# A change to a kernel

A Trainium2 kernel in raw Bass. Each change is traced through the code before it is run; then its result is given, and at the end why.

## The inputs

From the reference program:

~~~python
kernel_name = 'mk_vit_tower_cls_d2_tok_img768_r4_ea8677'
~~~

The reference program's inputs, by name, type and shape:

~~~text
x: float32 [32, 3, 96, 96]
cls_tok: float32 [1, 1, 192]
L0_tok_W: float32 [768, 192]
L0_tok_b: float32 [192]
L0_tok_positions: float32 [1, 192, 14, 14]
L0_tok_cls_embedding: float32 [1, 1, 192]
L0_attn_A_w1: float32 [192, 384]
L0_attn_A_b1: float32 [384]
L0_attn_A_w2: float32 [384, 16]
L0_attn_A_b2: float32 [16]
L0_attn_B_w1: float32 [192, 384]
L0_attn_B_b1: float32 [384]
L0_attn_B_w2: float32 [384, 16]
L0_attn_B_b2: float32 [16]
L0_attn_C_w1: float32 [192, 384]
L0_attn_C_b1: float32 [384]
L0_attn_C_w2: float32 [384, 16]
L0_attn_C_b2: float32 [16]
L0_attn_d_w1: float32 [192, 192]
L0_attn_d_b1: float32 [192]
L0_attn_d_w2: float32 [192, 192]
L0_attn_d_b2: float32 [192]
L0_attn_D_param: float32 [192]
L0_attn_log_dt: float32 [192]
L0_ffn_Wr: float32 [8, 192]
L0_ffn_Wi: float32 [8, 768, 192]
L0_ffn_bi: float32 [8, 768]
L0_ffn_Wo: float32 [8, 192, 768]
L0_ffn_bo: float32 [8, 192]
L1_attn_down_W: float32 [192, 96]
L1_attn_down_b: float32 [96]
L1_attn_up_W: float32 [96, 192]
L1_attn_up_b: float32 [192]
L1_attn_f_in_W: float32 [96, 384]
L1_attn_f_conv_w: float32 [192, 4]
L1_attn_f_conv_b: float32 [192]
L1_attn_f_xproj_W: float32 [192, 56]
L1_attn_f_dt_W: float32 [24, 192]
L1_attn_f_dt_b: float32 [192]
L1_attn_f_A_log: float32 [192, 16]
L1_attn_f_D: float32 [192]
L1_attn_f_out_W: float32 [192, 96]
L1_attn_f_ln_g: float32 [96]
L1_attn_f_ln_b: float32 [96]
L1_attn_b_in_W: float32 [96, 384]
L1_attn_b_conv_w: float32 [192, 4]
L1_attn_b_conv_b: float32 [192]
L1_attn_b_xproj_W: float32 [192, 56]
L1_attn_b_dt_W: float32 [24, 192]
L1_attn_b_dt_b: float32 [192]
L1_attn_b_A_log: float32 [192, 16]
L1_attn_b_D: float32 [192]
L1_attn_b_out_W: float32 [192, 96]
L1_attn_b_ln_g: float32 [96]
L1_attn_b_ln_b: float32 [96]
L1_ffn_router_w: float32 [8, 192]
L1_ffn_router_b: float32 [8]
L1_ffn_expert_w: float32 [8, 192, 192]
L1_ffn_expert_b: float32 [8, 192]
~~~

## The kernel

This version passes the check below. Parts that the changes do not touch are left out, as marked.

~~~python
import numpy as np
import concourse.bass as bass
from concourse import mybir
from contextlib import ExitStack
BATCH, SEQ, D = 32, 38, 192
GROUPS = 4
IMG = BATCH // GROUPS
T = IMG * SEQ
HALF = T // 2
GRID = 6
NP = GRID * GRID
KP, PDIM = 6, 128
DM, DR = 128, 64
PK = T + HALF
NSEQ = PK // SEQ
NS = 16
FB = 128 // NS
QB = 2
MAIN_BLOCKS, FEAT_BLOCKS = DM // FB, D // FB
# ... lines 20 to 25 stand in the diff
BN, RANK = 96, 24
TILES, TW = 3, 102
STARTS = (0, 101, 202)
EPS = 1e-5
A_MIN, A_MAX = 1e-13, 3e22
RESTART = 1e16
PAIRS = GROUPS * TILES * TW * 2
CAP_BLOCKS = -(-GROUPS * TILES * TW // 128)
BLOCKS = (PAIRS + EXPERTS * 127) // 128
assert BLOCKS % 3 == 0
SCATTERS = 16 * (2 * TILES + 1)
M_CHAIN = 17
NBLK = 128
def _layout(widths):
    at, out = 0, {}
    for name, width in widths:
        out[name] = (at, width)
        at += width
    return out, at
PAD = DM + DR + 2 * DR
W128A = [
    ("tok_W", KP * D), ("posm", NP), ("posr", NP), ("tok_b", 2), ("cls_m", 2), ("cls_r", 2),
    ("log_dt", 2), ("log_dtq", FEAT_BLOCKS), ("fAlog", FEAT_BLOCKS), ("bAlog", FEAT_BLOCKS),
    ("m1_w", 1344), ("m1_b", 11), ("m2_w", 9 * NBLK), ("m2_b", 3),
    ("d_b2", 2), ("D0", 2),
]
W128 = [
    ("ident", 128), ("gsum", 128 + MAIN_BLOCKS - 1), ("gsumr", 128 + DR + REST_BLOCKS - 1), ("d_w2", PAD), ("rank", EXPERTS),
    ("r_w", EXPERTS), ("eoff", EXPERTS), ("blk", CAP_BLOCKS), ("below", EXPERTS * EXPERTS), ("bid", BLOCKS), ("tri", TW),
    ("down", BN), ("down_b", 1), ("up", D), ("up_b", 2),
]
for _d in "fb":
    W128 += [(_d + "in_x", PAD), (_d + "in_z", PAD), (_d + "taps", 4 * PAD), (_d + "cb", 2), (_d + "xdt", RANK), (_d + "xb", NBLK), (_d + "xc", NBLK),
             (_d + "xdt_r", RANK), (_d + "xb_r", NBLK), (_d + "xc_r", NBLK), (_d + "dtw", PAD), (_d + "dtb", 2),
             (_d + "Dp", 2), (_d + "out", BN), (_d + "out_r", BN), (_d + "lng", 2)]
W128 += [("er_w", EXPERTS), ("er_b", 1), ("eb", D), ("ew", EXPERTS * D), ("ewp", EXPERTS // 2 * D), ("end", DR)]
ATA, C128A = _layout(W128A)
AT, C128 = _layout(W128)
W64A = [("m1_w", 1344), ("blank", DR)]
# ... lines 65 to 70 left out
    def __init__(self, sem, per_group, start=0):
        self.sem, self.per_group, self.start = sem, per_group, start
    def after(self, g, k):
        return g * self.per_group + (self.start + k)
# ... lines 75 to 78 left out
def vit_tower(nc, x_p, c128a, c64a, c128, c64, ex_m, ex_r, ex_b, out_m, out_r):
    fp32, bf16, i32, u32 = mybir.dt.float32, mybir.dt.bfloat16, mybir.dt.int32, mybir.dt.uint32
    ALU, ACT, AX = mybir.AluOpType, mybir.ActivationFunctionType, mybir.AxisListType
    with ExitStack() as ctx:
        def sb(name, shape, dt=fp32):
            return ctx.enter_context(nc.sbuf_tensor(name, shape, dt))
        def sem(name):
            return ctx.enter_context(nc.semaphore(name))
        def sig(name, per_group):
            return Signal(sem(name), per_group)
        CM = sb("CM", [128, C128])
        CR = sb("CR", [128, C64])
        ones_d = sb("ones_d", [128, 128])
        ones_bn = sb("ones_bn", [BN, BN])
        eps_col = sb("eps_col", [128, 1])
        posb_m = sb("posb_m", [128, NP])
        posb_r = sb("posb_r", [DR, NP])
# ... lines 96 to 98 left out
        WX = sb("WX", [128, 3, FFN + FT * D + FT])
        WXR = sb("WXR", [128, 3, FFN])
        WXB = sb("WXB", [128, 3, D])
        CMA = WX[:, :, :].rearrange("p b n -> p (b n)")[:, 0:C128A]
        CRA = WX[:, :, :].rearrange("p b n -> p (b n)")[:, C128A:C128A + C64A]
        assert C128A + C64A <= 3 * (FFN + FT * D + FT)
        def cm(name, a=0, b=None, p=128, p0=0):
            buf, (at, width) = (CMA, ATA[name]) if name in ATA else (CM, AT[name])
            return buf[p0:p, at + a:at + (width if b is None else b)]
# ... lines 108 to 110 left out
        def halves(name, of=None):
# ... lines 112 to 114 left out
        P, M, Q = Stage(), Stage(), Stage()
# ... lines 116 to 135 left out
        def scan_buffers(s, name):
            s.V = sb(name + "_V", [NBLK, T])
            s.R = sb(name + "_R", [NBLK, T])
            s.DL = sb(name + "_DL", [128, PK])
            s.UP = sb(name + "_UP", [128, PK])
            s.OM = sb(name + "_OM", [128, PK])
            s.WV = sb(name + "_WV", [128, PK])
            s.TM = sb(name + "_TM", [128, PK])
# ... lines 144 to 147 left out
        M.Cm, M.Cr, M.VE, M.RS, M.SQm, M.SQr, M.SQrK = Q.Cm, Q.Cr, Q.VE, Q.RS, Q.SQm, Q.SQr, Q.SQrK
        gate_buffers(M, "m")
        gate_buffers(Q, "q")
        M.ACCK = sb("m_ACC", [128, TILES * D + DR])
        M.ACC = M.ACCK[:, 0:TILES * D].rearrange("p (t n) -> p t n", t=TILES)
# ... lines 153 to 155 left out
        xp = sb("xp", [128, KP, IMG * NP])
# ... lines 157 to 162 left out
        ZS = sb("ZS", [128, PK])
# ... lines 164 to 166 left out
        dAK, BBK = (sb(x, [128, SLOTS * QB * T]) for x in ("dA", "BB"))
        aP = sb("aP", [128, 2, 2, PK])
# ... lines 169 to 179 left out
        dAq, BBq = (x[:, :].rearrange("p (a b t) -> p a b t", a=SLOTS, b=QB) for x in (dAK, BBK))
# ... lines 181 to 191 left out
        ZERO = WXR[:, :, :].rearrange("p b n -> p (b n)")[:, 0:CAP_BLOCKS * EXPERTS * D // 8]
# ... lines 193 to 196 left out
        for s, src, z, ur, gr in ((FW, Q, ZS[:, :], P.Xr, HIDr),
                                  (BW, P, aP[:, 1, 0, :], P.Xm[0:DR, :], HID[0:DR, 2, :])):
            s.DL, s.UP, s.OM, s.WV, s.TM = src.DL, src.UP, src.OM, src.WV, src.TM
# ... lines 200 to 206 left out
        HBm, HBr = HID[:, 0, :], HID[0:DR, 1, :]
        PS = ctx.enter_context(nc.psum_tensor("PS", [128, 8, 512], fp32))
        Y_BANK = (3, 0)
        MEAN_BANK, ROUTE_BANK = 4, 7
        HIDDEN_ORDER = (9, 10, 0, 1, 2, 3, 4, 5, 6, 7, 8)
        HIDDEN_BANKS = (5, 6)
        X_BANK, Z_BANK, L_BANK, Q_BANK, QR_BANK = 6, 5, 5, 7, 4
        AFTER_BANK, BW_BANK = Y_BANK, (1, 2)
        slots_d = nc.dram_tensor("slots_d", [EXPERTS * CAP_BLOCKS * 128, D], fp32, kind="Internal").ap()
        outs_d = nc.dram_tensor("outs_d", [BLOCKS * 128, D], fp32, kind="Internal").ap()
        gates_d = nc.dram_tensor("gates_d", [EXPERTS, T], fp32, kind="Internal").ap()
        rows_d = nc.dram_tensor("rows_d", [2, 2, D, T], fp32, kind="Internal").ap()
        h_md = nc.dram_tensor("h_md", [GROUPS, DM, T], fp32, kind="Internal").ap()
# ... lines 220 to 226 stand in the diff
        s_block = [sem(f"s_block{i}") for i in range(3)]
        s_wide = [sem(f"s_wide{i}") for i in range(3)]
        s_narrow = [sem(f"s_narrow{i}") for i in range(3)]
        out_rows = [sem(f"out_rows{i}") for i in range(3)]
        h_loaded, keep_loaded, gathered = sig("h_loaded", 32), sig("keep_loaded", 16), sig("gathered", 16 * 2 * TILES)
        stored, out_free = sig("stored", 32), sig("out_free", 1)
        negA_bounded, prep_pool, prep_act = sem("negA_bounded"), sem("prep_pool"), sem("prep_act")
        blank = sem("blank")
        BLANKS = 18
        def norm_signals(s, n, count):
            s.ln_mean, s.ln_var = sig(n + "_ln_mean", count), sig(n + "_ln_var", count)
            s.ln_centred, s.ln_squares = sig(n + "_ln_centred", 2 * count), sig(n + "_ln_squares", 2 * count)
            s.ln_log, s.ln_rstd, s.ln_x = sig(n + "_ln_log", count), sig(n + "_ln_rstd", count), sig(n + "_ln_x", count)
        def gate_signals(s, n):
            s.logits_mm, s.logits_ready, s.logits_T = sig(n + "_logits_mm", 1), sig(n + "_logits_ready", 1), sig(n + "_logits_T", 1)
            s.gap_ready, s.ratio_ready = sig(n + "_gap_ready", 1), sig(n + "_ratio_ready", 1)
        norm_signals(P, "p", 1)
        norm_signals(M, "m", 1)
        for s, was in ((L, M), (Q, P)):
            s.ln_mean, s.ln_var, s.ln_centred, s.ln_squares = (later(x) for x in (was.ln_mean, was.ln_var, was.ln_centred, was.ln_squares))
            s.ln_log, s.ln_rstd, s.ln_x = later(was.ln_log), later(was.ln_rstd), later(was.ln_x)
        gate_signals(M, "m")
# ... lines 249 to 255 stand in the diff
        P.rows_written, rows_written = both_passes("rows_written", 96)
        P.landed, landed = zip(*(both_passes(f"landed{i}", 32 * QSTEPS // SLOTS) for i in range(SLOTS)))
        (P.b_times_w, b_times_w), (P.decay_ready, decay_ready) = (both_passes(x, QSTEPS) for x in ("b_times_w", "decay_ready"))
        P.scanned, q_scanned = both_passes("q_scanned", QSTEPS)
        P.product, q_product = both_passes("q_product", QSTEPS)
# ... lines 261 to 267 stand in the diff
        xtok_mm, xtok_copied = sig("xtok_mm", 2), sig("xtok_copied", 2)
        scan_out = sig("scan_out", 1)
        pair_ready, ranks_mm, slots_ready = sig("pair_ready", 1), sig("ranks_mm", 1), sig("slots_ready", 1)
        table, table_ready = sem("table"), sem("table_ready")
        t_mm, xt_copied, wide_mm, gelu_ready = sig("t_mm", 1), sig("xt_copied", 1), sig("wide_mm", 2), sig("gelu_ready", 2)
        narrow_mm, y_copied = sig("narrow_mm", 1), sig("y_copied", 1)
        rows_ready, rows_chain, mixed = sig("rows_ready", 1), sig("rows_chain", 3), sig("mixed", TILES)
        final = Signal(sem("final"), 1, start=1)
        tok_mm = sig("tok_mm", 2)
        hid_mm, hid_ready = sig("hid_mm", 11), sig("hid_ready", 11)
        a_mm, b1_mm, c1_mm = sig("a_mm", 1), sig("b1_mm", 1), sig("c1_mm", 1)
        a_ready, b1_ready, c1_ready = sig("a_ready", 1), sig("b1_ready", 1), sig("c1_ready", 1)
        delta_mm, delta_ready, packed_x = sig("delta_mm", 1), sig("delta_ready", 1), sig("packed_x", 1)
        ap_ready, b_times_a = sig("ap_ready", QSTEPS), sig("b_times_a", QSTEPS)
# ... lines 282 to 295 left out
        def seqs(ap):
            return ap.rearrange("p (s t) -> p s t", t=SEQ)
        PARTS = [(slice(0, 128), slice(0, T), slice(0, T), slice(0, DM)),
                 (slice(0, DR), slice(T, PK), slice(0, HALF), slice(DM, D)),
                 (slice(DR, 128), slice(T, PK), slice(HALF, T), slice(DM, D))]
        MAIN_REST = (slice(0, T), slice(T, PK))
# ... lines 302 to 329 left out
        def landings(k, c):
            return k * (QSTEPS // SLOTS) + c // SLOTS + 1
        def follower(i, p):
            return (i, p + 1) if p < 2 else (i + 1, 0)
        def previous(i, p):
            return (i, p - 1) if p else (i - 1, 2)
        def is_end(b):
            return isinstance(b, int) and b == BLOCKS - 1
        def early(b, n):
            return isinstance(b, int) and b < n
        def is_first(g):
            return isinstance(g, int) and g == 0
        def is_last(g):
            return isinstance(g, int) and g == GROUPS - 1
# ... lines 344 to 350 stand in the diff
                sp.dma_start(CM[:, a:b], c128[:, a:b]).then_inc(s_const[i], 16)
                a, b = SEG64[i], SEG64[i + 1]
# ... lines 353 to 360 stand in the diff
                    sp.dma_start(rows_d[p % 2, kind, 0:DM, :], x[:, 0:T]).then_inc(P.rows_written.sem, 16)
                    sp.dma_start(rows_d[p % 2, kind, DM:D, 0:HALF], x[0:DR, T:PK]).then_inc(P.rows_written.sem, 16)
                    sp.dma_start(rows_d[p % 2, kind, DM:D, HALF:T], x[DR:128, T:PK]).then_inc(P.rows_written.sem, 16)
            def fill_slot(k, c, slot, signal):
                for kind, ring in enumerate((dAq, BBq)):
                    rows, per, j = rows_d[k, kind, 0:DM, :], MAIN_BLOCKS, c * QB
                    if j >= MAIN_BLOCKS:
                        rows, per, j = rows_d[k, kind, DM:D, :], REST_BLOCKS, j - MAIN_BLOCKS
                    rows = rows.rearrange("(i j) t -> i j t", j=per)[:, j:j + QB, :].rearrange("i j t -> i (j t)")
                    sp.dma_start(ring[:, slot].rearrange("p b t -> p (b t)"),
                                 rows.unsqueeze(0).broadcast_to([NS, FB, QB * T])).then_inc(signal.sem, 16)
            def read_first_rows(s, c):
                if s or c >= SLOTS:
                    sp.wait_ge(P.scanned.sem, P.scanned.after(s, c - SLOTS + 1))
                fill_slot(s % 2, c, c % SLOTS, P.landed[c % SLOTS])
            def first(s, p, m):
                if s is not None:
                    sp.wait_ge(P.rows_written.sem, P.rows_written.after(s, 96))
                for c in range(QSTEPS):
                    if c == 5:
                        if m is not None:
                            sp.wait_ge(scan_out.sem, scan_out.after(m, 1))
                            sp.dma_start(h_md[m], M.Hm[:, :]).then_inc(h_stored.sem, 16)
                            sp.dma_start(h_rd[m], M.Hr[:, :]).then_inc(h_stored.sem, 16)
                        if follows(p) is not None:
                            sp.wait_ge(tok_mm.sem, tok_mm.after(p, 2))
                            sp.dma_start(xp[:, :, :], x_p[p + 1]).then_inc(s_x, 16)
                    if c == QSTEPS - 1 and p is not None:
# ... lines 389 to 394 stand in the diff
                return sp.value_load(tab_expert[0:1, bass.ds(b, 1)], min_val=0, max_val=EXPERTS - 1)
            def load_wide(expert, p):
                sp.dma_start(WX[:, p, 0:WI], ex_m[bass.ds(expert, 1), :, 0:WI].rearrange("e p n -> p (e n)")).then_inc(s_wide[p], 16)
                sp.dma_start(WXR[DR:128, p, :], ex_r[bass.ds(expert, 1), :, :].rearrange("e p n -> p (e n)")).then_inc(s_wide[p], 16)
            def load_narrow(expert, p):
                sp.dma_start(WX[:, p, WI:], ex_m[bass.ds(expert, 1), :, WI:].rearrange("e p n -> p (e n)")).then_inc(s_narrow[p], 16)
                sp.dma_start(WXB[:, p, :], ex_b[bass.ds(expert, 1), :, :].rearrange("e p n -> p (e n)").broadcast_to([128, D])).then_inc(s_narrow[p], 16)
            def place_of(b):
                return sp.value_load(tab_rows[0:1, bass.ds(b, 1)], min_val=0, max_val=EXPERTS * CAP_BLOCKS - 1)
            def load_rows(place, p):
                sp.dma_start(XB[:, p, :], slots_d.rearrange("(a r) n -> a r n", r=128)[bass.ds(place, 1), :, :].rearrange("a r n -> r (a n)")).then_inc(s_block[p], 16)
            def load_block(i, p):
                b = 3 * i + p
                place, expert = place_of(b), expert_of(b)
# ... lines 409 to 417 left out
            sp.wait_ge(s_zero, 128)
# ... lines 419 to 448 left out
            def write_rows(g, k):
                sp.wait_ge(Q.w_ready.sem, Q.w_ready.after(g, k + 1))
                for kind, x in enumerate((DIRS[k].DL, DIRS[k].WV)):
                    sp.dma_start(rows_d[k, kind, 0:DM, :], x[:, 0:T]).then_inc(rows_written.sem, 16)
                    sp.dma_start(rows_d[k, kind, DM:D, 0:HALF], x[0:DR, T:PK]).then_inc(rows_written.sem, 16)
                    sp.dma_start(rows_d[k, kind, DM:D, HALF:T], x[DR:128, T:PK]).then_inc(rows_written.sem, 16)
            def rows_there(g, k):
                sp.wait_ge(rows_written.sem, rows_written.after(g, 96 * (k + 1)))
            def read_rows(g, k, c):
                n, slot = k * QSTEPS + c, c % SLOTS
                if n >= SLOTS or not is_first(g):
                    sp.wait_ge(q_scanned.sem, q_scanned.after(g, n - SLOTS + 1))
# ... lines 461 to 502 left out
        def _(pool):
            pool.sem_inc(out_free.sem, 1)
            nc.gpsimd.memset(ones_d[:, :], 1.0 / D)
# ... lines 506 to 511 left out
            def decay_step(s, c):
                slot = c % SLOTS
# ... lines 514 to 528 left out
            def first(s, p, m):
                for c in range(QSTEPS):
# ... lines 531 to 538 left out
                    if m is not None and c == 9:
                        pool.wait_ge(s_zero, 128)
# ... lines 541 to 598 left out
        def _(act):
            act.wait_ge(s_const[0], 64)
# ... lines 601 to 605 left out
            nc.scalar.activation(posb_m[:, :], cm("posm"), ACT.Identity, bias=cm("tok_b", 0, 1))
            nc.scalar.activation(posb_r[:, :], cm("posr", p=DR), ACT.Identity, bias=cm("tok_b", 1, 2, p=DR)).then_inc(prep_act, 1)
# ... lines 608 to 615 left out
            def log_of(s, rows, bank, log):
                nc.scalar.activation(s.VE[0:rows, :], PS[0:rows, bank, 0:T], ACT.Ln, bias=eps_col[0:rows, :]).then_inc(log.sem, 1)
# ... lines 618 to 620 left out
            def both_rstd(p, m):
                parts = [(s, g, bank) for s, g, bank in ((M, m, ROUTE_BANK), (P, p, MEAN_BANK)) if g is not None]
                for s, g, bank in parts:
                    act.wait_ge(s.ln_var.sem, s.ln_var.after(g, 1))
                    nc.scalar.activation(s.VE[:, :], PS[:, bank, 0:T], ACT.Ln, bias=eps_col[:, :]).then_inc(s.ln_log.sem, 1)
# ... lines 626 to 636 left out
            def logits(s, g, bank, bias):
                act.wait_ge(s.logits_mm.sem, s.logits_mm.after(g, 1))
                kw = {} if bias is None else {"bias": bias}
# ... lines 640 to 643 left out
            def hidden(g, first, last):
                for i in range(first, last):
# ... lines 646 to 648 left out
                    nc.scalar.activation(dst, PS[0:rows, HIDDEN_BANKS[i % 2], 0:T], ACT.Silu,
                                         bias=cm("m1_b", j, j + 1, p=rows)).then_inc(hid_ready.sem, 1)
            def inputs(g, k):
                d, s = "fb"[k], DIRS[k]
                act.wait_ge(in_mm.sem, in_mm.after(g, 2 * k + 1))
                nc.scalar.activation(s.ZS, PS[:, Z_BANK, 0:PK], ACT.Silu)
                act.wait_ge(in_mm.sem, in_mm.after(g, 2 * k + 2))
                for h, cols in enumerate(MAIN_REST):
                    nc.scalar.activation(s.UP[:, cols], PS[:, X_BANK, cols], ACT.Silu, bias=cm(d + "cb", h, h + 1))
                nc.scalar.activation(s.URr[:, 0:HALF], PS[0:DR, X_BANK, T:PK], ACT.Silu, bias=cm(d + "cb", 1, 2, p=DR))
                nc.scalar.activation(s.URr[:, HALF:T], PS[DR:128, X_BANK, T:PK], ACT.Silu, bias=cm(d + "cb", 1, 2, p0=DR)).then_inc(u_ready.sem, 1)
# ... lines 660 to 662 left out
            def raw_steps(g, k):
# ... lines 664 to 667 left out
                for h, cols in enumerate(MAIN_REST):
                    nc.scalar.activation(DIRS[k].DL[:, cols], PS[:, Z_BANK, cols], ACT.Identity, bias=cm(d + "dtb", h, h + 1))
                    last = nc.scalar.activation(DIRS[k].TM[:, cols], PS[:, Z_BANK, cols], ACT.Abs, bias=cm(d + "dtb", h, h + 1))
                last.then_inc(dt_raw.sem, 1)
            def step_logs(g, k, out):
# ... lines 673 to 679 left out
                if g is not None:
                    act.wait_ge(exp_dt.sem, exp_dt.after(g, k + 1))
                    if k or not is_first(g):
                        act.wait_ge(Q.w_ready.sem, Q.w_ready.after(g, k))
                    nc.scalar.activation(LZ, s.OM[:, :], ACT.Ln, bias=1.0).then_inc(log_dt_ready.sem, 1)
                if out is not None:
                    power_of(Q, BN, bn_log, bn_rstd, *out)
            def q_decay(g, k, c):
                slot = c % SLOTS
# ... lines 689 to 699 left out
                    q_decay(g + 1, 0, c - QSTEPS)
            def p_decay(g, c):
                if c == 0:
                    act.wait_ge(a_ready.sem, a_ready.after(g, 1))
                if g or c >= EXPS:
                    act.wait_ge(b_times_a.sem, b_times_a.after(g, c - EXPS + 1))
                    act.wait_ge(ap_ready.sem, ap_ready.after(g, c - EXPS + 1))
                for i in range(QB):
                    j = c * QB + i
                    last = nc.scalar.activation(EXq[:, c % EXPS, i, :], AS[g % 2][:, :], ACT.Exp, scale=neg_dtq[:, j:j + 1])
                last.then_inc(P.decay_ready.sem, 1)
            def output(g, k):
                act.wait_ge(out_mm.sem, out_mm.after(g, k + 1))
                nc.scalar.activation(DIRS[k].YT, PS[0:BN, AFTER_BANK[k], 0:T], ACT.Copy).then_inc(out_copied.sem, 1)
# ... lines 714 to 719 stand in the diff
                        p_decay(s, n + AHEAD)
                    elif p is not None and n + AHEAD >= QSTEPS:
                        p_decay(p, n + AHEAD - QSTEPS)
                    if n == 2:
                        if p is not None:
                            squares(P, p, 0)
                        if m is not None:
                            squares(M, m, 0)
                    if n == 3:
                        both_rstd(p, m)
                    if n == 4:
                        if m is not None:
                            logits(M, m, ROUTE_BANK, None)
                        if p is not None:
                            hidden(p, 0, 4)
                    if n == 5 and p is not None:
                        act.wait_ge(P.ln_x.sem, P.ln_x.after(p, 1))
                        if s is not None:
                            act.wait_ge(P.w_ready.sem, P.w_ready.after(s, 1))
# ... lines 739 to 752 stand in the diff
                        if p is not None:
                            act.wait_ge(a_mm.sem, a_mm.after(p, 1))
                            nc.scalar.activation(AS[p % 2][:, :], PS[:, HIDDEN_BANKS[1], 0:T], ACT.Abs, bias=cm("m2_b", 0, 1)).then_inc(a_ready.sem, 1)
                            act.wait_ge(b1_mm.sem, b1_mm.after(p, 1))
                            nc.scalar.activation(PS[:, BW_BANK[p % 2], 0:T], PS[:, BW_BANK[p % 2], 0:T], ACT.Identity, bias=cm("m2_b", 1, 2)).then_inc(b1_ready.sem, 1)
                            act.wait_ge(c1_mm.sem, c1_mm.after(p, 1))
                            nc.scalar.activation(CS[p % 2][:, :], PS[:, HIDDEN_BANKS[0], 0:T], ACT.Identity, bias=cm("m2_b", 2, 3)).then_inc(c1_ready.sem, 1)
                    if n == 8 and m is not None:
                        act.wait_ge(xtok_mm.sem, xtok_mm.after(m, 1))
                        act.wait_ge(scatter_free.sem, scatter_free.after(m, 1))
                        nc.scalar.activation(XTOK[0:TW, 0:2, :], PS[0:TW, MEAN_BANK, 0:2 * D].rearrange("p (t n) -> p t n", n=D), ACT.Copy).then_inc(xtok_copied.sem, 1)
                        act.wait_ge(xtok_mm.sem, xtok_mm.after(m, 2))
                        nc.scalar.activation(XTOK[0:TW, 2, :], PS[0:TW, MEAN_BANK, 0:D], ACT.Copy).then_inc(xtok_copied.sem, 1)
            first_pass(act, first)
            def gelus(i, p):
# ... lines 768 to 770 left out
                for h in range(2):
                    act.wait_ge(wide_mm.sem, wide_mm.after(b, h + 1))
                    for j in range(HALF_FT):
                        f = h * HALF_FT + j
                        last = nc.scalar.activation(HX[:, p, f, :], PS[:, WIDE_BANK + 2 * p + h, j * 128:(j + 1) * 128], ACT.Gelu,
                                                    bias=WX[:, p, FFN + f:FFN + f + 1])
# ... lines 777 to 805 left out
            def part_b(g, tail, nxt):
                for n in range(QSTEPS):
# ... lines 808 to 820 left out
                    if nxt is not None:
                        if n == 3:
                            act.wait_ge(bott_mm.sem, bott_mm.after(nxt, 1))
                            nc.scalar.activation(hb(0), seqs(PS[0:BN, L_BANK, 0:T]), ACT.Identity, bias=cm("down_b", p=BN)).then_inc(bott_ready.sem, 1)
# ... lines 825 to 842 left out
            act.wait_ge(s_const[2], 32)
            second_pass(act, part_a, part_b)
        @block.vector
        def _(dve):
            for part in (CRA[DR:128, :], CR[DR:128, :], P.HrK[DR:128, :], P.XrK[DR:128, :], P.SQrK[DR:128, :], HIDrK[DR:128, :],
# ... lines 848 to 850 left out
                nc.vector.memset(part, 0.0).then_inc(blank, 1)
            dve.wait_ge(blank, BLANKS)
            dve.wait_ge(s_const[0], 64)
# ... lines 854 to 858 left out
            def link(s, g, ins):
                links[s] += 1
                ins.then_inc(s.chain.sem, 1)
                dve.wait_ge(s.chain.sem, s.chain.after(g, links[s]))
# ... lines 863 to 877 left out
            def gates_top(s, g, bank):
# ... lines 879 to 881 left out
                link(s, g, nc.vector.tensor_copy(L, PS[0:TW, bank, 0:TILES * EXPERTS].rearrange("p (t e) -> p t e", e=EXPERTS)))
                def pick(src, m, oh):
                    link(s, g, nc.vector.tensor_reduce(m, src, AX.X, ALU.max))
                    link(s, g, nc.vector.tensor_tensor(q, src, over(m), ALU.is_equal))
                    link(s, g, nc.vector.tensor_tensor(q, q, rank, ALU.mult))
                    link(s, g, nc.vector.tensor_reduce(rk, q, AX.X, ALU.max))
                    link(s, g, nc.vector.tensor_tensor(oh, q, over(rk), ALU.is_equal))
                pick(L, m1, oh1)
                link(s, g, nc.vector.scalar_tensor_tensor(L2, oh1, -3.0e38, L, ALU.mult, ALU.add))
# ... lines 891 to 896 left out
            def gates_weights(s, g):
                (L, q, oh1, oh2, L2, w), (m1, m2, gap, ratio, den, inv, w2, rk) = gate_views(s)
                dve.wait_ge(s.ratio_ready.sem, s.ratio_ready.after(g, 1))
                link(s, g, nc.vector.tensor_scalar(den, ratio, 1.0, None, ALU.add))
                dve.wait_ge(shift_exp.sem, shift_exp.after(g, 1))
                link(s, g, nc.vector.tensor_reduce(rk, s.gate[0:TW, 7], AX.X, ALU.add))
                link(s, g, nc.vector.scalar_tensor_tensor(den, rk, 1e-9, den, ALU.mult, ALU.add))
                link(s, g, nc.vector.reciprocal(inv, den))
                link(s, g, nc.vector.tensor_tensor(w2, ratio, inv, ALU.mult))
                link(s, g, nc.vector.tensor_tensor(oh1, oh1, over(inv), ALU.mult))
                link(s, g, nc.vector.tensor_tensor(oh2, oh2, over(w2), ALU.mult))
                nc.vector.tensor_tensor(w, oh1, oh2, ALU.add).then_inc(s.gates_ready.sem, 1)
            def route(g):
# ... lines 910 to 912 left out
                link(M, g, nc.vector.tensor_scalar(den, ratio, 1.0, None, ALU.add))
                link(M, g, nc.vector.reciprocal(kw1, den))
                nc.vector.tensor_tensor(kw2, ratio, kw1, ALU.mult)
            def give_slots(g):
                (L, q, oh1, oh2, pos, pair), _ = gate_views(M)
                slot1, slot2 = (KEEP[:, :, 2 * EXPERTS + j] for j in (2, 3))
                dve.wait_ge(ranks_mm.sem, ranks_mm.after(g, 1))
                link(M, g, nc.vector.tensor_tensor(pos, PS[0:TW, ROUTE_BANK, 0:TILES * EXPERTS].rearrange("p (t e) -> p t e", e=EXPERTS),
# ... lines 921 to 923 left out
                link(M, g, nc.vector.tensor_tensor(L, oh2, pos, ALU.mult))
                nc.vector.tensor_reduce(slot1, q, AX.X, ALU.add)
                link(M, g, nc.vector.tensor_reduce(slot2, L, AX.X, ALU.add))
# ... lines 927 to 933 left out
            def first_b_product(g, c):
                slot = c % SLOTS
# ... lines 936 to 940 left out
            def first_step(g, c):
                slot = c % SLOTS
# ... lines 943 to 955 left out
            def b_product(g, k, c):
                slot = c % SLOTS
# ... lines 958 to 962 left out
            def direction_step(g, k, c):
                n, slot, back = k * QSTEPS + c, c % SLOTS, k == 1
# ... lines 965 to 974 left out
            def tokens(g):
                for k in range(2):
                    Hs, rows, pos, cls, bank = ((P.Hm, 128, posb_m, "cls_m", HIDDEN_BANKS[0]), (P.Hr, DR, posb_r, "cls_r", HIDDEN_BANKS[1]))[k]
                    hv = seqs(Hs[:, :])
                    nc.vector.tensor_copy(hv[:, :, 0:2], cm(cls, p=rows).unsqueeze(1).broadcast_to([rows, IMG, 2]))
                    dve.wait_ge(tok_mm.sem, tok_mm.after(g, k + 1))
                    last = nc.vector.tensor_tensor(hv[:, :, 2:SEQ],
                                                   PS[0:rows, bank, 0:IMG * NP].rearrange("p (b t) -> p b t", t=NP),
                                                   pos[:, :].unsqueeze(1).broadcast_to([rows, IMG, NP]), ALU.add)
                last.then_inc(P.residual.sem, 1)
                dve.wait_ge(P.residual.sem, P.residual.after(g, 1))
            def first_scan_input(g):
                dve.wait_ge(delta_ready.sem, delta_ready.after(g, 1))
                dve.wait_ge(packed_x.sem, packed_x.after(g, 1))
# ... lines 989 to 1003 stand in the diff
                    last = nc.vector.tensor_tensor(h[:, toks], BASE[g % 2][rows, cols], PS[rows, Y_BANK[g % 2], cols], ALU.add)
                last.then_inc(scan_out.sem, 1)
                dve.wait_ge(scan_out.sem, scan_out.after(g, 1))
            def steps(g, k):
                s = DIRS[k]
                links[PREP] = 5 * k
                dve.wait_ge(dt_raw.sem, dt_raw.after(g, k + 1))
                dve.wait_ge(exp_dt.sem, exp_dt.after(g, k + 1))
                link(PREP, g, nc.vector.tensor_scalar(s.TM[:, :], s.OM[:, :], 1.0, -1.0, ALU.add, ALU.add))
                dve.wait_ge(log_dt_ready.sem, log_dt_ready.after(g, k + 1))
                link(PREP, g, nc.vector.tensor_tensor(s.OM[:, :], s.OM[:, :], s.TM[:, :], ALU.subtract))
                link(PREP, g, nc.vector.tensor_tensor(s.OM[:, :], s.OM[:, :], LZ, ALU.add))
                link(PREP, g, nc.vector.scalar_tensor_tensor(s.DL[:, :], s.DL[:, :], 0.0, s.OM[:, :], ALU.max, ALU.add))
                link(PREP, g, nc.vector.tensor_tensor(s.WV[:, :], s.DL[:, :], s.UP[:, :], ALU.mult))
                assert links[PREP] == 5 * k + 5, links[PREP]
                first = slice(SEQ - 1, SEQ) if k == 1 else slice(0, 1)
                nc.vector.memset(seqs(s.DL[:, :])[:, :, first], RESTART).then_inc(Q.w_ready.sem, 1)
            def gated_output(g, k):
                d, s = "fb"[k], DIRS[k]
                dve.wait_ge(q_summed.sem, q_summed.after(g, (k + 1) * QSTEPS))
                for h, cols in enumerate(MAIN_REST):
                    last = nc.vector.scalar_tensor_tensor(s.TM[:, cols], s.UP[:, cols], cm(d + "Dp", h, h + 1), PS[:, Y_BANK[k], cols], ALU.mult, ALU.add)
# ... lines 1026 to 1028 left out
                nc.vector.tensor_tensor(s.GRr[:, 0:HALF], s.TM[0:DR, T:PK], s.ZS[0:DR, T:PK], ALU.mult)
                nc.vector.tensor_tensor(s.GRr[:, HALF:T], s.TM[DR:128, T:PK], s.ZS[DR:128, T:PK], ALU.mult).then_inc(y_gated.sem, 1)
# ... lines 1031 to 1034 left out
            def output_norm(g, k):
# ... lines 1036 to 1038 left out
                link(NORM, g, nc.vector.tensor_tensor(Q.Cm[0:BN, :], Q.Cm[0:BN, :], Q.RS[0:BN, :], ALU.mult))
                nc.vector.tensor_scalar(YS[:, k, :], Q.Cm[0:BN, :], cm(d + "lng", 0, 1, p=BN), cm(d + "lng", 1, 2, p=BN),
                                        ALU.mult, ALU.add).then_inc(bn_done.sem, 1)
            def first(s, p, m):
                links[M], links[P] = 0, 0
                for n in range(QSTEPS):
# ... lines 1045 to 1051 left out
                    if n == 1:
                        if p is not None:
                            centre(P, P, p, 0, MEAN_BANK)
# ... lines 1055 to 1064 left out
                    if n == 7:
                        if p is not None:
                            first_scan_input(p)
                            assert links[P] == P.chain.per_group, links[P]
                        if m is not None:
                            route(m)
                    if n == 8 and m is not None:
                        give_slots(m)
                        assert links[M] == M.chain.per_group, ("M", links[M])
            dve.wait_ge(prep_act, 3)
            dve.wait_ge(s_const[1], 32)
# ... lines 1076 to 1083 left out
            used, blocks, start, delta, end, last_b = (counts[:, j, :] for j in range(6))
# ... lines 1085 to 1093 left out
            nc.vector.scalar_tensor_tensor(delta, start, 128.0, cm("eoff", p=TW), ALU.mult, ALU.subtract)
# ... lines 1095 to 1125 left out
            dve.wait_ge(s_const[2], 32)
# ... lines 1127 to 1138 left out
            def find_rows(g):
                rows_links[0] = 0
                (L, q, oh1, oh2, L2, w), _ = gate_views(M)
                dve.wait_ge(keep_loaded.sem, keep_loaded.after(g, 16))
                db = delta.unsqueeze(1).broadcast_to([TW, TILES, EXPERTS])
# ... lines 1144 to 1206 left out
            def part_b(g, tail, nxt):
                for n in range(QSTEPS):
# ... lines 1209 to 1218 left out
                    if tail is not None:
# ... lines 1220 to 1224 left out
                        if n == 5:
                            gates_weights(Q, tail)
                            assert links[Q] == Q.chain.per_group, ("Q", links[Q])
                        if n == 6:
                            gates_rows(Q, tail, Q_BANK)
                    if n == 7:
                        if nxt is not None:
                            if g is not None:
                                dve.wait_ge(out_mm.sem, out_mm.after(g, 1))
                            steps(nxt, 0)
                        if g is not None:
                            output_norm(g, 0)
            second_pass(dve, part_a, part_b)
# ... lines 1238 to 1244 stand in the diff
                mm(out, wm, s.Xm[:, :], True, False)
                return mm(out, wr, s.XrK[:, :], False, True)
            def mean(s, src, g, li, bank):
                mm(PS[:, bank, 0:T], ones_d[:, :], src.Hm[:, :], True, False)
                mm(PS[:, bank, 0:T], ones_d[:, :], src.HrK[:, :], False, True).then_inc(s.ln_mean.sem, 1)
            def variance(s, g, li, bank):
                pe.wait_ge(s.ln_squares.sem, s.ln_squares.after(g, 2 * li + 2))
                mm(PS[:, bank, 0:T], ones_d[:, :], s.SQm, True, False)
                mm(PS[:, bank, 0:T], ones_d[:, :], s.SQrK[:, :], False, True).then_inc(s.ln_var.sem, 1)
            def hidden(g, first, last):
                for i in range(first, last):
                    a = HIDDEN_ORDER[i] * 128
                    if i >= 2:
                        pe.wait_ge(hid_ready.sem, hid_ready.after(g, i - 1))
# ... lines 1259 to 1285 left out
            def project_z(k):
                main, lower, upper = (w[0:BN, :] for w in halves("fb"[k] + "in_z"))
                out, x = PS[:, Z_BANK, :], hb(0)
                mm(seqs(out[:, 0:T]), main, x, True, True)
                mm(seqs(out[:, T:PK]), lower, x[:, 0:IMG // 2, :], True, False)
                return mm(seqs(out[:, T:PK]), upper, x[:, IMG // 2:, :], False, True)
            def project_taps(k):
# ... lines 1293 to 1295 left out
                for s in range(4):
                    w, x = tap(s)
                    mm(seqs(out[:, 0:T]), w[:, 0:128], x, s == 0, s == 3)
                for s in range(4):
                    w, x = tap(s)
                    mm(seqs(out[:, T:PK]), w[:, 192:320], x[:, 0:IMG // 2, :], s == 0, False)
                    last = mm(seqs(out[:, T:PK]), w[:, 128:256], x[:, IMG // 2:, :], False, s == 3)
                return last
            def packed(out, name, x, p=128):
                main, lower, upper = (w[0:p, :] for w in halves(name))
                mm(out[:, 0:T], main, x[:, 0:T], True, True)
                mm(out[:, T:PK], lower, x[:, 0:HALF], True, False)
                return mm(out[:, T:PK], upper, x[:, HALF:T], False, True)
# ... lines 1309 to 1336 left out
            def add_states(bank, c):
                for i in range(QB):
# ... lines 1339 to 1342 left out
                    else:
                        at = FEAT_BLOCKS - 1 - j
                        mm(PS[:, bank, T:PK], cm("gsumr", DR + at, DR + at + 128), x[:, 0:HALF], j == MAIN_BLOCKS, False)
                        last = mm(PS[:, bank, T:PK], cm("gsumr", at, at + 128), x[:, HALF:T], False, j == FEAT_BLOCKS - 1)
                return last
            def first_sum(g, c):
# ... lines 1349 to 1351 left out
                add_states(Y_BANK[g % 2], c).then_inc(P.summed.sem, 1)
            def sum_step(g, k, c):
# ... lines 1354 to 1357 left out
                add_states(Y_BANK[k], c).then_inc(q_summed.sem, 1)
            def token_rows(g, tiles):
                for t in tiles:
                    a, col = STARTS[t], t % 2 * D
                    mm(PS[0:TW, MEAN_BANK, col:col + DM], M.Xm[:, a:a + TW], cm("ident"), True, True)
                    last = mm(PS[0:TW, MEAN_BANK, col + DM:col + D], M.XrK[:, a:a + TW], cm("ident", 0, DR), True, True)
                last.then_inc(xtok_mm.sem, 1)
            def ranks(g):
                pe.wait_ge(pair_ready.sem, pair_ready.after(g, 1))
                tri = cm("tri", p=TW)
                for t in range(TILES + 1):
                    out = PS[0:TW, ROUTE_BANK, t * EXPERTS:(t + 1) * EXPERTS]
                    for u in range(min(t + 1, TILES)):
                        last = mm(out, tri if u == t else ones_tw[:, :], M.gate[0:TW, 5, u, :], u == 0, u == min(t, TILES - 1))
                last.then_inc(ranks_mm.sem, 1)
            def patch_products(g, k):
                lo = (0, DM)[k]
                for j in range(KP):
# ... lines 1376 to 1382 stand in the diff
                patch_products(p, 0)
                patch_products(p, 1)
# ... lines 1385 to 1390 stand in the diff
                    if n == 1:
                        if p is not None:
                            pe.wait_ge(P.residual.sem, P.residual.after(p, 1))
                            mean(P, P, p, 0, MEAN_BANK)
                        if m is not None:
                            pe.wait_ge(scan_out.sem, scan_out.after(m, 1))
                            mean(M, M, m, 0, ROUTE_BANK)
                    if n == 4:
                        if m is not None:
                            pe.wait_ge(s_const[1], 32)
                            pe.wait_ge(s_const[2], 32)
                            logits(M, m, ROUTE_BANK, cm("r_w", 0, 128), cr("r_w", 0, 128))
                        if p is not None:
                            pe.wait_ge(P.ln_x.sem, P.ln_x.after(p, 1))
                            hidden(p, 0, 4)
                    if n == 5:
                        if p is not None:
                            pe.wait_ge(hid_ready.sem, hid_ready.after(p, 2))
                            (mw, ml, mu), (rw, rl, ru) = halves("d_w2"), halves("d_w2", cr)
                            out = PS[:, MEAN_BANK, :]
                            mm(out[:, 0:T], mw, HID[:, 9, :], True, False)
                            mm(out[:, 0:T], rw, HIDrK[:, :], False, True)
                            mm(out[:, T:PK], ml, HID[:, 9, 0:HALF], True, False)
                            mm(out[:, T:PK], rl, HIDrK[:, 0:HALF], False, False)
                            mm(out[:, T:PK], mu, HID[:, 9, HALF:T], False, False)
                            mm(out[:, T:PK], ru, HIDrK[:, HALF:T], False, True).then_inc(delta_mm.sem, 1)
# ... lines 1417 to 1421 left out
                    if n == 7:
# ... lines 1423 to 1429 left out
                        if m is not None:
                            ranks(m)
                            if p is not None:
                                pe.wait_ge(delta_ready.sem, delta_ready.after(p, 1))
# ... lines 1434 to 1441 left out
                    if n == 2:
                        if p is not None:
                            variance(P, p, 0, MEAN_BANK)
# ... lines 1445 to 1592 left out
def _main_zero(v):
    v = np.asarray(v)
    out = np.zeros((128, 2, v.shape[1]), np.float32)
# ... lines 1596 to 1600 left out
def _arrays(inp):
    I = {k: np.asarray(v) for k, v in inp.items()}
    x = I["x"].reshape(GROUPS, IMG, 3, GRID, 16, GRID, 16).transpose(0, 2, 4, 6, 1, 3, 5)
    x_p = np.ascontiguousarray(x.reshape(GROUPS, KP, 128, IMG * NP).transpose(0, 2, 1, 3))
    c128, c64 = np.zeros((128, C128), np.float32), np.zeros((DR, C64), np.float32)
    c128a, c64a = np.zeros((128, C128A), np.float32), np.zeros((DR, C64A), np.float32)
    def put(name, a):
        a = _rows(a)
        buf, (at, width) = (c128a, ATA[name]) if name in ATA else (c128, AT[name])
# ... lines 1610 to 1616 left out
    def with_blanks(w):
        w = _rows(w)
        none = np.zeros((w.shape[0], DR), np.float32)
        return np.concatenate([w[:, 0:DM], none, w[:, DM:D], none], axis=1)
    put("tok_W", I["L0_tok_W"].reshape(KP, 128, D).transpose(1, 0, 2))
    near = np.arange(GRID) * 14 // GRID
    pos = I["L0_tok_positions"][0][:, near][:, :, near].reshape(D, NP)
    put("posm", pos[0:DM])
    put("posr", pos[DM:D])
    put("tok_b", _main_rest(I["L0_tok_b"]))
    cls = np.stack([I["cls_tok"][0, 0], I["L0_tok_cls_embedding"][0, 0]], axis=1)
    put("cls_m", cls[0:DM])
    put("cls_r", cls[DM:D])
    put("ident", np.eye(128, dtype=np.float32))
    for name, per, lead in (("gsum", MAIN_BLOCKS, 0), ("gsumr", REST_BLOCKS, DR)):
        ones = np.zeros((NS, FB, 128 + lead + per - 1), np.float32)
# ... lines 1633 to 1640 left out
    b1 = np.concatenate([b1, np.zeros(64, np.float32)]).reshape(11, 128).T
# ... lines 1642 to 1646 left out
    put("d_b2", _main_rest(I[a + "d_b2"]))
# ... lines 1648 to 1668 left out
    for d in "fb":
        p = b + d + "_"
# ... lines 1671 to 1695 left out
    return {"x_p": x_p, "c128a": c128a, "c64a": c64a, "c128": c128, "c64": c64, "ex_m": ex_m, "ex_r": ex_r, "ex_b": ex_b}
# ... lines 1697 to 1708 left out
~~~

## The check

Each version is built for the chip and then run in the instruction-level simulator with its race detector on. The run must end, and the outputs must be finite and agree with the reference within bounds. A version can fail by a data race, a semaphore race, a deadlock, NaN or inf, wrong values, a read of memory that it has not written, or a refusal by the build. The simulator fills memory that was never written with NaN and refuses most reads of bytes that still belong to an earlier tile. The race detector takes semaphore waits and drains, with what follows from them, as order. Queue order serves between TensorE's matmuls and transposes, except in the row-tile case below; on another engine it does not order a compute instruction's write after an earlier compute instruction's read, whatever the distance. It also counts as data races, when nothing orders them, two engines on one PSUM bank and 32-partition quadrant, reads included; two matmuls from different row tiles of one tiling mode into one bank and quadrant; and two Pool instructions in which different Q7 cores both read or both write the same 16 partitions, the cores being counted from each operand's start partition. A wait on an engine's compute instruction covers its earlier compute instructions. Most reads of SBUF or PSUM bytes last written under another tensor's name are refused, padding included.

## Change 1, to the kernel above

~~~diff
--- before.py
+++ after.py
@@ -20,6 +20,7 @@
 REST_BLOCKS = FEAT_BLOCKS - MAIN_BLOCKS
 QSTEPS = FEAT_BLOCKS // QB
 SLOTS, AHEAD, EXPS = 4, 2, 3
+WARM = 24
 MIX_PARTS, MIX_FROM = 6, QSTEPS - 2
 EXPERTS, FFN = 8, 768
 FT = FFN // 128
@@ -220,7 +221,7 @@
         h_rd = nc.dram_tensor("h_rd", [GROUPS, DR, T], fp32, kind="Internal").ap()
         keep_d = nc.dram_tensor("keep_d", [GROUPS, TW, TILES * (2 * EXPERTS + 4)], fp32, kind="Internal").ap()
         s_const = [sem(f"s_const{i}") for i in range(3)]
-        s_x = sem("s_x")
+        s_x, s_tok = sem("s_x"), sem("s_tok")
         turn_taken = sem("turn_taken")
         s_zero = sem("s_zero")
         h_stored, scattered, scatter_free = sig("h_stored", 32), sig("scattered", SCATTERS), sig("scatter_free", 1)
@@ -249,7 +250,7 @@
         gate_signals(Q, "q")
         M.acc_started, M.back_T = sig("m_acc_started", 1), sig("m_back_T", 1)
         Q.gates_ready, Q.gates_T, Q.gates_T_ready = (sig("q_" + x, 1) for x in ("gates_ready", "gates_T", "gates_T_ready"))
-        P.w_ready, Q.w_ready = sig("p_w_ready", 1), sig("q_w_ready", 2)
+        P.w_ready, Q.w_ready, base_ready = sig("p_w_ready", 1), sig("q_w_ready", 2), sig("base_ready", 1)
         def both_passes(name, count):
             one = sig(name, count)
             return one, Signal(one.sem, 2 * count, GROUPS * count)
@@ -261,7 +262,7 @@
         P.summed, q_summed = both_passes("q_summed", QSTEPS)
         b_mm, c_mm, c_copied, y_taken = sig("b_mm", 2), sig("c_mm", 2), sig("c_copied", 2), sig("y_taken", 2)
         P.residual, M.residual, Q.residual = sig("p_residual", 1), sig("m_residual", 1), sig("q_residual", 1)
-        P.chain, M.chain, Q.chain = sig("p_chain", 2), sig("m_chain", M_CHAIN), sig("q_chain", 19)
+        P.chain, M.chain, Q.chain = sig("p_chain", 1), sig("m_chain", M_CHAIN), sig("q_chain", 19)
         PREP.chain, NORM.chain = sig("prep_chain", 10), sig("norm_chain", 2)
         P.work = P
         hb_copied = sig("hb_copied", 1)
@@ -344,7 +345,8 @@
         @block.sync
         def _(sp):
             sp.dma_start(xp[:, :, :], x_p[0, :, :, :]).then_inc(s_x, 16)
-            sp.dma_start(CMA, c128a[:, :]).then_inc(s_const[0], 16)
+            sp.dma_start(CMA[:, 0:KP * D], c128a[:, 0:KP * D]).then_inc(s_tok, 16)
+            sp.dma_start(CMA[:, KP * D:], c128a[:, KP * D:]).then_inc(s_const[0], 16)
             sp.dma_start(CRA[0:DR, :], c64a[:, :]).then_inc(s_const[0], 16)
             for i in range(3):
                 a, b = SEG128[i], SEG128[i + 1]
@@ -353,8 +355,6 @@
                 sp.dma_start(CR[0:DR, a:b], c64[:, a:b]).then_inc(s_const[i], 16)
             sp.wait_ge(prep_pool, 2)
             zeros = slots_d.rearrange("(p j r) n -> p j (r n)", p=128, j=8)
-            for j in range(8):
-                sp.dma_start(zeros[:, j, :], ZERO).then_inc(s_zero, 16)
             def write_first_rows(p):
                 sp.wait_ge(P.w_ready.sem, P.w_ready.after(p, 1))
                 for kind, x in enumerate((P.DL, P.WV)):
@@ -389,6 +389,8 @@
                         write_first_rows(p)
                     if s is not None:
                         read_first_rows(s, c)
+                    if s == 0 and c >= SLOTS:
+                        sp.dma_start(zeros[:, c - SLOTS, :], ZERO).then_inc(s_zero, 16)
             first_pass(sp, first)
             WI = FFN + FT
             def expert_of(b):
@@ -714,6 +716,12 @@
             def output_squares(g, k):
                 act.wait_ge(bn_centred.sem, bn_centred.after(g, k + 1))
                 nc.scalar.activation(Q.SQm[0:BN, :], Q.Cm[0:BN, :], ACT.Square).then_inc(bn_squares.sem, 1)
+            def delta(s, p):
+                act.wait_ge(delta_mm.sem, delta_mm.after(p, 1))
+                if s is not None:
+                    act.wait_ge(P.rows_written.sem, P.rows_written.after(s, 96))
+                nc.scalar.activation(P.DL[:, 0:T], PS[:, MEAN_BANK, 0:T], ACT.Sigmoid, bias=cm("d_b2", 0, 1))
+                nc.scalar.activation(P.DL[:, T:PK], PS[:, MEAN_BANK, T:PK], ACT.Sigmoid, bias=cm("d_b2", 1, 2)).then_inc(delta_ready.sem, 1)
             def first(s, p, m):
                 for n in range(QSTEPS):
                     if s is not None and n + AHEAD < QSTEPS:
@@ -739,14 +747,13 @@
                         nc.scalar.activation(P.UP[:, 0:T], P.Xm[:, :], ACT.Copy)
                         nc.scalar.activation(P.UP[0:DR, T:PK], P.Xr[:, 0:HALF], ACT.Copy)
                         nc.scalar.activation(P.UP[DR:128, T:PK], P.Xr[:, HALF:T], ACT.Copy).then_inc(packed_x.sem, 1)
+                        if s is None:
+                            delta(s, p)
                         hidden(p, 4, 8)
                     if n == 6 and p is not None:
                         hidden(p, 8, 11)
-                        act.wait_ge(delta_mm.sem, delta_mm.after(p, 1))
                         if s is not None:
-                            act.wait_ge(P.rows_written.sem, P.rows_written.after(s, 96))
-                        nc.scalar.activation(P.DL[:, 0:T], PS[:, MEAN_BANK, 0:T], ACT.Sigmoid, bias=cm("d_b2", 0, 1))
-                        nc.scalar.activation(P.DL[:, T:PK], PS[:, MEAN_BANK, T:PK], ACT.Sigmoid, bias=cm("d_b2", 1, 2)).then_inc(delta_ready.sem, 1)
+                            delta(s, p)
                     if n == 7:
                         if m is not None:
                             ratio(M, m)
@@ -989,15 +996,16 @@
                 link(P, g, nc.vector.tensor_scalar(P.OM[:, :], P.DL[:, :], -1.0, 1.0, ALU.mult, ALU.add))
                 for h, cols in enumerate(MAIN_REST):
                     nc.vector.scalar_tensor_tensor(P.WV[:, cols], P.OM[:, cols], dt0[:, h:h + 1], P.UP[:, cols], ALU.mult, ALU.mult)
-                link(P, g, nc.vector.memset(seqs(P.DL[:, :])[:, :, 0:1], 0.0))
+                nc.vector.memset(seqs(P.DL[:, :])[:, :, 0:1], 0.0).then_inc(P.w_ready.sem, 1)
                 for rows, cols, toks, feats in PARTS:
                     x, h, D0 = (P.Xm, P.Hm, cm("D0", 0, 1)) if feats.start == 0 else (P.Xr, P.Hr, cm("D0", 1, 2, p=DR))
                     last = nc.vector.scalar_tensor_tensor(BASE[g % 2][rows, cols], x[:, toks], D0, h[:, toks], ALU.mult, ALU.add)
-                last.then_inc(P.w_ready.sem, 1)
+                last.then_inc(base_ready.sem, 1)
             def first_scan_output(g, before):
                 if before >= 0:
                     dve.wait_ge(h_stored.sem, h_stored.after(before, 32))
                     dve.wait_ge(M.ln_centred.sem, M.ln_centred.after(before, 2))
+                dve.wait_ge(base_ready.sem, base_ready.after(g, 1))
                 dve.wait_ge(P.summed.sem, P.summed.after(g, QSTEPS))
                 for rows, cols, toks, feats in PARTS:
                     h = M.Hm if feats.start == 0 else M.Hr
@@ -1238,7 +1246,8 @@
         @block.tensor
         def _(pe):
             pe.wait_ge(prep_pool, 1)
-            pe.wait_ge(blank, BLANKS)
+            for _ in range(WARM):
+                nc.tensor.matmul(PS[:, Y_BANK[1], 0:128], ones_d[:, :], ones_d[:, :], start=True, stop=True)
             def mm(out, lhsT, rhs, first, last):
                 return nc.tensor.matmul(out, lhsT, rhs, start=first, stop=last)
             def both(out, s, wm, wr):
@@ -1376,7 +1385,7 @@
                     last = mm(PS[:, HIDDEN_BANKS[k], 0:IMG * NP], cm("tok_W", j * D + lo, j * D + lo + 128), xp[:, j, :], j == 0, j == KP - 1)
                 last.then_inc(tok_mm.sem, 1)
             def patches(p):
-                pe.wait_ge(s_const[0], 64)
+                pe.wait_ge(s_tok, 16)
                 pe.wait_ge(s_x, 16 * p + 16)
                 if p:
                     pe.wait_ge(c1_ready.sem, c1_ready.after(p - 1, 1))
@@ -1385,6 +1394,8 @@
             def first(s, p, m):
                 if p == 0:
                     patches(0)
+                    pe.wait_ge(blank, BLANKS)
+                    pe.wait_ge(s_const[0], 64)
                 for n in range(QSTEPS):
                     if n == 0 and m is not None:
                         first_sum(m, QSTEPS - 1)
~~~

### Trace

1. The hunks in order.
- `WARM = 24` is new.
- `s_tok` is a new semaphore.
- `base_ready` is a new signal, one per group.
- `P.chain` falls from 2 to 1 per group.
- The load of `CMA` is split at column `KP * D`. The first part signals `s_tok`, the rest `s_const[0]`.
- The eight zero stores to `slots_d` leave the SP preamble and go to `first`, under `s == 0 and c >= SLOTS`.
- ACT's sigmoid into `P.DL` becomes `delta(s, p)`. It runs at n = 5 if `s is None`, else at n = 6.
- On DVE the `P.w_ready` increment moves from the last BASE write to the memset of `P.DL`. BASE signals `base_ready`, and `first_scan_output` waits for it.
- PE loses its early `blank` wait, gains 24 matmuls into `PS` bank `Y_BANK[1]` = 0, waits `s_tok` 16 instead of `s_const[0]` 64 in `patches`, and takes the `blank` and `s_const[0]` waits after `patches(0)`.

2. Counts on `s_const[0]`. Before: `CMA`, `CRA`, the `CM` segment and the `CR` segment give 4 x 16 = 64. After: `CMA[:, KP * D:]`, `CRA`, `CM`, `CR` again give 64. `s_tok` gets one 16, and `patches` waits for 16. ACT and DVE still wait for 64, and nothing printed on them reads `tok_W`. The counts agree.

3. Warm matmuls. `ones_d` is written by the Pool memset, and PE waits `prep_pool` 1 first. That increment stands in lines left out, but the passing code relied on the same wait for its `ones_d` reads. The output is 128 fp32 columns, 512 bytes, in one bank, with start=True. Bank 0 is next used for Y of odd groups, written by PE itself in queue order. ACT and DVE touch it only after `summed`. This closes.

4. `patches(0)` without `blank`. It reads `tok_W` and `xp` over all 128 partitions. The printed `blank` memsets cover `CRA[DR:128]`, `CR`, `P.HrK`, `P.XrK` and other buffers of that kind. `CRA` lies in columns `C128A` onward of the same `WX`, disjoint from `tok_W`. The `blank` wait follows before `mean`, the first reader of `HrK`. This closes.

5. Does `s_tok` cover every byte of `tok_W` that PE reads? The first DMA writes columns 0:1152, since KP * D = 6 * 192. The reader is `cm("tok_W", j * D + lo, j * D + lo + 128)` with `lo = (0, DM)[k]`, and `ATA["tok_W"]` starts at 0.
- k = 0, j = 0 reads columns 0:128. k = 0, j = 5 reads 960:1088. Both are inside.
- k = 1, j = 0 reads 128:256. k = 1, j = 3 reads 704:832. Both are inside.
- k = 1, j = 5 starts at 5 * 192 + 128 = 1088 and ends at 1216, which is 64 columns past 1152.
Columns 1152:1216 hold `posm` (36 columns) and the first 28 of `posr`. They are written by the second DMA, `CMA[:, KP * D:]`, whose completion is on `s_const[0]`.

6. Does another wait order that last stationary read after the second DMA? Before `patches(0)`, PE waits `prep_pool` 1, `s_tok` 16 and `s_x` 16. `s_x` belongs to the `xp` load, issued before both parts. `s_const[0]` is waited only after `patches(0)`. The Trainium skill's page "DMA: Bandwidth & Descriptors" says two DMAs on one queue are not ordered in completion and only the full semaphore count shows that data landed; here the DMA in question is even the later one. `prep_pool` 1 comes from Pool's preamble, partly left out; nothing printed there has Pool wait on `s_const[0]`. So the write of 1152:1216 by SP's DMA and the read by PE are unordered: a data race. The previous code waited 64 on `s_const[0]`, which covered it.

7. Is the effect visible in values? Weight columns 64:128 of the k = 1 products give PSUM partitions 64:128 of `HIDDEN_BANKS[1]`, and `tokens` reads only `PS[0:DR]`. So the values of an early read would stay in unused partitions, and later hidden products start with fresh values. The fault is the unordered access itself, possibly a read of unwritten bytes if the second DMA is late. The second part carries about 2,600 columns against eleven earlier fp32 matmuls of 288 columns, so landing first is plausible.

8. The moved `w_ready`. In `first_scan_input` the WV products, the memset and BASE run in a row. The memset's increment covers the WV writes before it, so SP reads of `DL` and `WV` are ordered. The `DL` memset follows the linked `tensor_scalar` that read `DL`. The chain is now one link, matching `sig("p_chain", 1)`. BASE reads `P.Hm` and `P.Xm` after the memset. Next turn `tokens` writes `P.Hm` on DVE without a wait before its `tensor_copy`. Formerly any DVE wait on landed rows, through `rows_written` and `w_ready`, covered the BASE reads. Now it covers only up to the memset, and `base_ready` is waited only in `first_scan_output`. DVE lines 1045 to 1051 are left out, so this second hazard stays possible, and it is also a data race.

9. `delta` at n = 5 when `s is None`. PE issues `delta_mm` after `hid_ready` 2, both of which ACT gives at n = 4 through `hidden(p, 0, 4)`. PE does not need `packed_x` for it, so no cycle appears. With no s there are no rows of an earlier scan to protect in `DL`.

10. Zero stores. QSTEPS is 24 / 2 = 12, so c runs 4 to 11 and j 0 to 7. Eight stores give 128, as the waits on `s_zero` expect. SP has passed `prep_pool` 2 before them. Pool's wait of 128 sits under `m is not None`, a turn after s = 0, so no deadlock shows.

11. Weighing. The PE read of columns 1152:1216 against the unfinished `CMA` tail load is unordered on every schedule. The `P.Hm` hazard is a possible second of the same kind. A refusal for unwritten bytes is less likely, given the timing. The forecast is a data race reported at the token products.

Verdict before the run: it fails with a data race (chance of passing: 5 in 100).

### Result

The version failed with a data race.

~~~text
RaceCondition: Single-core race (core 0)
READ(WX) without proper synchronization with prior op WRITE(WX) that updates s_const0 to 16, but this READ only waited on s_const0 >= 0. The prior op is SDMA packets on HWDGE queue of SP (qSPDynamicHW) engines 0,1,2,3,4,5,6,7,8,9,10,11,12,13,14,15 (#2 on engine 0).
Prior Instruction I-54 :  SP DMACopy out=[dt.float32@WX_set+1152:[[5778, 128], [1, 2666]]] in=[dt.float32@c128a_set+1152:[[3818, 128], [1, 2666]]] queue=qSPDynamicHW mode=Copy oob_is_err=True cce_op=AluOpType.bypass single_packet=False ant_dge_precooked=True  update:S[s_const0]+=16
Current Instruction I-5411 :  PE Matmult out=[dt.float32@PS_set+3072:[[4096, 128], [1, 288]]] in=[dt.float32@xp_set+1440:[[1728, 128], [1, 288]], dt.float32@WX_set+1088:[[5778, 128], [1, 128]]] start_tensor_calc=False stop_tensor_calc=True tile_size=(128, 128) tile_position=(0, 0)  update:S[tok_mm]++1
~~~

## Trying a fix

Step 5 found this fault and step 6 the missing order: I-5411 reads `WX` columns 1088:1216, while I-54 writes 1152 onward under `s_const0`. A repair must keep the k = 1 read inside `tok_W`. Step 8's unguarded `P.Hm` overwrite needs `base_ready` too.

~~~diff
--- before.py
+++ after.py
@@ -981,4 +981,6 @@
                                              flat(BBq[:, slot], back), 0.0, ALU.mult, ALU.add).then_inc(q_scanned.sem, 1)
             def tokens(g):
+                if g:
+                    dve.wait_ge(base_ready.sem, base_ready.after(g - 1, 1))
                 for k in range(2):
                     Hs, rows, pos, cls, bank = ((P.Hm, 128, posb_m, "cls_m", HIDDEN_BANKS[0]), (P.Hr, DR, posb_r, "cls_r", HIDDEN_BANKS[1]))[k]
@@ -1381,7 +1383,7 @@
                 last.then_inc(ranks_mm.sem, 1)
             def patch_products(g, k):
-                lo = (0, DM)[k]
+                lo, rows = ((0, DM), (DM, DR))[k]
                 for j in range(KP):
-                    last = mm(PS[:, HIDDEN_BANKS[k], 0:IMG * NP], cm("tok_W", j * D + lo, j * D + lo + 128), xp[:, j, :], j == 0, j == KP - 1)
+                    last = mm(PS[0:rows, HIDDEN_BANKS[k], 0:IMG * NP], cm("tok_W", j * D + lo, j * D + lo + rows), xp[:, j, :], j == 0, j == KP - 1)
                 last.then_inc(tok_mm.sem, 1)
             def patches(p):
~~~

The k = 1 weights now end at column 1152, all under `s_tok`, and `tokens` reads exactly the 64 partitions still written. The new wait orders `BASE`'s reads before `P.Hm` is overwritten, and its increment comes from an earlier turn, so it should not deadlock. It also orders successive `base_ready` increments. The residual risk is a left-out reader that leaned on the later `w_ready`, or on the early `blank` wait; both look unlikely. Chance of passing: 84 in 100.

The patched version passed the check.

The run confirms that all the token weights PE reads are now under `s_tok`; on a chip the patched version was not run. The narrowed product cures the reported race and keeps the split load. The "must" in the try is too strong: a wait of 64 on `s_const[0]` before the last k = 1 product would also order the wide read (not run). "`P.Hm` overwrite needs `base_ready` too" is a guess at the left-out lines 1045 to 1051: no message showed that hazard, and no run tested the wait alone. It may be more order than needed, and holds `tokens` back until the previous group's `BASE` is written.

## Why change 1 failed

The rule is on the Trainium skill's page "DMA: Bandwidth & Descriptors": only a DMA's full semaphore count shows that its data landed. Before the change, `pe.wait_ge(s_const[0], 64)` covered the overhang of the last window.

By the code, a chip would run the same unordered read, but the stray columns feed only output partitions 64 to 127. `tokens` reads `PS[0:rows]` with rows = 64, so the result should be unharmed (not run).

The trace in hindsight. The forecast was right. Step 5 decided it, and step 6 showed that no wait covers the range; both hold. Steps 3 and 6 rested partly on Pool's preamble, and step 3 also on PSUM users, in left-out lines. Step 8's doubt about `P.Hm` rested on left-out DVE lines, and the runs leave it open: the first stopped at another race, and the patched version adds a wait there. Its pass bears on the warm matmuls, the early `delta` and the moved zero stores, though none was tested alone.

To carry over. When one load is split in two and a reader waits only for the first part, compute the reader's widest slice on its last trip, fixed 128-column windows included, and compare its end with the split column.
